# Expert down-projection lag shortened by one tick; packing-buffer zeroing and layer-norm constant halving moved within set-up

A Trainium2 kernel in raw Bass, reviewed for correctness before it was run.

## The reference

~~~python
import numpy as np
import jax
import jax.numpy as jnp
def _softmax(x, axis=-1):
    return jax.nn.softmax(x, axis=axis)
def _gelu(x):
    return jax.nn.gelu(x, approximate=True)
def _silu(x):
    return jax.nn.silu(x)
def _sigmoid(x):
    return jax.nn.sigmoid(x)
def _layernorm(x, axis=-1, eps=1e-05):
    m = jnp.mean(x, axis=axis, keepdims=True)
    v = jnp.var(x, axis=axis, keepdims=True)
    return (x - m) / jnp.sqrt(v + eps)
def _scatter_add(tgt, idx, src, axis=0):
    return tgt.at[idx].add(src)
def _segment_sum(src, seg, n):
    return jax.ops.segment_sum(src, seg, n)
kernel_name = 'mk_macaron_d1_jaxref_r8_dacf1b'
def setup_inputs(seed: int=0):
    np.random.seed(seed)
    _w = jnp.asarray
    def _L0_attn_setup():
        import jax, jax.numpy as jnp
        import numpy as np
        D_MODEL = 128
        NUM_HEADS = 16
        SEG = 64
        DIL = 4
        HEAD_DIM = D_MODEL // NUM_HEADS
        key = jax.random.key(seed)
        ks = jax.random.split(key, 5)
        B, S = (4, 512)
        sc = D_MODEL ** (-0.5)
        def w(k):
            return jax.random.normal(k, (D_MODEL, D_MODEL), jnp.float32) * sc
        z = jnp.zeros((D_MODEL,), jnp.float32)
        return {'x': jax.random.normal(ks[0], (B, S, D_MODEL), jnp.float32), 'Wq': w(ks[1]), 'bq': z, 'Wk': w(ks[2]), 'bk': z, 'Wv': w(ks[3]), 'bv': z, 'Wo': w(ks[4]), 'bo': z}
    _L0_attn_in = _L0_attn_setup()
    def _L0_ffn_setup():
        import jax, jax.numpy as jnp
        import numpy as np
        DIM, HEADS, EXPERTS, DFF = (128, 16, 8, 512)
        EPS = 1e-05
        def layernorm(x, g, b):
            mu = jnp.mean(x, -1, keepdims=True)
            var = jnp.mean(jnp.square(x - mu), -1, keepdims=True)
            return (x - mu) * jax.lax.rsqrt(var + EPS) * g + b
        key = jax.random.key(seed)
        ks = jax.random.split(key, 12)
        s = lambda d: 1.0 / np.sqrt(d)
        return {'x': jax.random.normal(ks[0], (2, 256, DIM), jnp.float32), 'conv_w': jax.random.normal(ks[1], (DIM, DIM, 3), jnp.float32) * s(DIM * 3), 'conv_b': jnp.zeros((DIM,), jnp.float32), 'wqkv': jax.random.normal(ks[2], (3 * DIM, DIM), jnp.float32) * s(DIM), 'bqkv': jnp.zeros((3 * DIM,), jnp.float32), 'wo': jax.random.normal(ks[3], (DIM, DIM), jnp.float32) * s(DIM), 'bo': jnp.zeros((DIM,), jnp.float32), 'ln1_g': jnp.ones((DIM,), jnp.float32), 'ln1_b': jnp.zeros((DIM,), jnp.float32), 'gate_w': jax.random.normal(ks[4], (DIM, EXPERTS), jnp.float32) * s(DIM), 'gate_b': jnp.zeros((EXPERTS,), jnp.float32), 'w1': jax.random.normal(ks[5], (EXPERTS, DIM, DFF), jnp.float32) * s(DIM), 'b1': jnp.zeros((EXPERTS, DFF), jnp.float32), 'w2': jax.random.normal(ks[6], (EXPERTS, DFF, DIM), jnp.float32) * s(DFF), 'b2': jnp.zeros((EXPERTS, DIM), jnp.float32), 'ln2_g': jnp.ones((DIM,), jnp.float32), 'ln2_b': jnp.zeros((DIM,), jnp.float32)}
    _L0_ffn_in = _L0_ffn_setup()
    _d = {'L0_attn_x': _L0_attn_in['x'], 'L0_attn_Wq': _L0_attn_in['Wq'], 'L0_attn_bq': _L0_attn_in['bq'], 'L0_attn_Wk': _L0_attn_in['Wk'], 'L0_attn_bk': _L0_attn_in['bk'], 'L0_attn_Wv': _L0_attn_in['Wv'], 'L0_attn_bv': _L0_attn_in['bv'], 'L0_attn_Wo': _L0_attn_in['Wo'], 'L0_attn_bo': _L0_attn_in['bo'], 'L0_ffn_conv_w': _L0_ffn_in['conv_w'], 'L0_ffn_conv_b': _L0_ffn_in['conv_b'], 'L0_ffn_wqkv': _L0_ffn_in['wqkv'], 'L0_ffn_bqkv': _L0_ffn_in['bqkv'], 'L0_ffn_wo': _L0_ffn_in['wo'], 'L0_ffn_bo': _L0_ffn_in['bo'], 'L0_ffn_ln1_g': _L0_ffn_in['ln1_g'], 'L0_ffn_ln1_b': _L0_ffn_in['ln1_b'], 'L0_ffn_gate_w': _L0_ffn_in['gate_w'], 'L0_ffn_gate_b': _L0_ffn_in['gate_b'], 'L0_ffn_w1': _L0_ffn_in['w1'], 'L0_ffn_b1': _L0_ffn_in['b1'], 'L0_ffn_w2': _L0_ffn_in['w2'], 'L0_ffn_b2': _L0_ffn_in['b2'], 'L0_ffn_ln2_g': _L0_ffn_in['ln2_g'], 'L0_ffn_ln2_b': _L0_ffn_in['ln2_b']}
    _x0 = _d['L0_attn_x']
    _d['L0_attn_x'] = jax.random.normal(jax.random.fold_in(jax.random.key(seed), 1), (8, 512, 128), dtype=_x0.dtype)
    del _x0
    return _d
def reference(L0_attn_x, L0_attn_Wq, L0_attn_bq, L0_attn_Wk, L0_attn_bk, L0_attn_Wv, L0_attn_bv, L0_attn_Wo, L0_attn_bo, L0_ffn_conv_w, L0_ffn_conv_b, L0_ffn_wqkv, L0_ffn_bqkv, L0_ffn_wo, L0_ffn_bo, L0_ffn_ln1_g, L0_ffn_ln1_b, L0_ffn_gate_w, L0_ffn_gate_b, L0_ffn_w1, L0_ffn_b1, L0_ffn_w2, L0_ffn_b2, L0_ffn_ln2_g, L0_ffn_ln2_b):
    def _L0_attn_ref(x, Wq, bq, Wk, bk, Wv, bv, Wo, bo):
        import jax, jax.numpy as jnp
        import numpy as np
        D_MODEL = 128
        NUM_HEADS = 16
        SEG = 64
        DIL = 4
        HEAD_DIM = D_MODEL // NUM_HEADS
        B, S, D = x.shape
        H, hd, seg, r = (NUM_HEADS, HEAD_DIM, SEG, DIL)
        scaling = hd ** (-0.5)
        Q = x @ Wq + bq
        K = x @ Wk + bk
        V = x @ Wv + bv
        pad = -S % seg
        if pad:
            Q = jnp.pad(Q, ((0, 0), (0, pad), (0, 0)))
            K = jnp.pad(K, ((0, 0), (0, pad), (0, 0)))
            V = jnp.pad(V, ((0, 0), (0, pad), (0, 0)))
        n = (S + pad) // seg
        sd = seg // r
        def split(t):
            return t.reshape(B, n, sd, r, H, hd)
        offs = jnp.arange(H) % r
        hidx = jnp.arange(H)
        Qs = split(Q)[:, :, :, offs, hidx, :]
        Ks = split(K)[:, :, :, offs, hidx, :]
        Vs = split(V)[:, :, :, offs, hidx, :]
        scores = jnp.einsum('bnshd,bnshd->bnsh', Qs, Ks) * scaling
        probs = jax.nn.softmax(scores, axis=2)
        attn = probs[..., None] * Vs
        out = jnp.zeros((B, n, sd, r, H, hd), x.dtype)
        out = out.at[:, :, :, offs, hidx, :].set(attn)
        out = out.reshape(B, n * seg, D)[:, :S]
        return out @ Wo + bo
    def _L0_ffn_ref(x, conv_w, conv_b, wqkv, bqkv, wo, bo, ln1_g, ln1_b, gate_w, gate_b, w1, b1, w2, b2, ln2_g, ln2_b):
        import jax, jax.numpy as jnp
        import numpy as np
        DIM, HEADS, EXPERTS, DFF = (128, 16, 8, 512)
        EPS = 1e-05
        def layernorm(x, g, b):
            mu = jnp.mean(x, -1, keepdims=True)
            var = jnp.mean(jnp.square(x - mu), -1, keepdims=True)
            return (x - mu) * jax.lax.rsqrt(var + EPS) * g + b
        B, S, D = x.shape
        H, dh = (HEADS, D // HEADS)
        xt = jnp.transpose(x, (0, 2, 1))
        xt = jax.lax.conv_general_dilated(xt, conv_w, (1,), [(1, 1)], dimension_numbers=('NCH', 'OIH', 'NCH'))
        x = jnp.transpose(xt + conv_b[None, :, None], (0, 2, 1))
        qkv = x @ wqkv.T + bqkv
        q, k, v = jnp.split(qkv, 3, axis=-1)
        q = q.reshape(B, S, H, dh).transpose(0, 2, 1, 3)
        k = k.reshape(B, S, H, dh).transpose(0, 2, 1, 3)
        v = v.reshape(B, S, H, dh).transpose(0, 2, 1, 3)
        scores = jnp.einsum('bhqd,bhkd->bhqk', q, k) / jnp.sqrt(jnp.float32(dh))
        attn = jax.nn.softmax(scores, axis=-1)
        ctx = jnp.einsum('bhqk,bhkd->bhqd', attn, v)
        ctx = ctx.transpose(0, 2, 1, 3).reshape(B, S, D)
        attn_out = ctx @ wo.T + bo
        x = layernorm(x + attn_out, ln1_g, ln1_b)
        probs = jax.nn.softmax(x @ gate_w + gate_b, axis=-1)
        h = jax.nn.relu(jnp.einsum('bsd,edf->bsef', x, w1) + b1)
        y = jnp.einsum('bsef,efd->bsed', h, w2) + b2
        moe_out = jnp.einsum('bse,bsed->bsd', probs, y)
        x = layernorm(x + moe_out, ln2_g, ln2_b)
        return x
    x = L0_attn_x
    x = x + 0.5 * _L0_ffn_ref(_layernorm(x, axis=-1), L0_ffn_conv_w, L0_ffn_conv_b, L0_ffn_wqkv, L0_ffn_bqkv, L0_ffn_wo, L0_ffn_bo, L0_ffn_ln1_g, L0_ffn_ln1_b, L0_ffn_gate_w, L0_ffn_gate_b, L0_ffn_w1, L0_ffn_b1, L0_ffn_w2, L0_ffn_b2, L0_ffn_ln2_g, L0_ffn_ln2_b)
    x = x + _L0_attn_ref(_layernorm(x, axis=-1), L0_attn_Wq, L0_attn_bq, L0_attn_Wk, L0_attn_bk, L0_attn_Wv, L0_attn_bv, L0_attn_Wo, L0_attn_bo)
    x = x + 0.5 * _L0_ffn_ref(_layernorm(x, axis=-1), L0_ffn_conv_w, L0_ffn_conv_b, L0_ffn_wqkv, L0_ffn_bqkv, L0_ffn_wo, L0_ffn_bo, L0_ffn_ln1_g, L0_ffn_ln1_b, L0_ffn_gate_w, L0_ffn_gate_b, L0_ffn_w1, L0_ffn_b1, L0_ffn_w2, L0_ffn_b2, L0_ffn_ln2_g, L0_ffn_ln2_b)
    return x
_drawn_inputs = setup_inputs
def setup_inputs(seed=0):
    import zlib
    import numpy as np
    out = dict(_drawn_inputs(seed))
    spreads = {'L0_attn_bq': (0.0, 2.0),
     'L0_attn_bk': (0.0, 0.8),
     'L0_attn_bv': (0.0, 0.8),
     'L0_attn_bo': (0.0, 0.1),
     'L0_ffn_conv_b': (0.0, 0.1),
     'L0_ffn_bqkv': (0.0, 0.1),
     'L0_ffn_bo': (0.0, 0.1),
     'L0_ffn_ln1_g': (1.0, 0.2),
     'L0_ffn_ln1_b': (0.0, 0.1),
     'L0_ffn_gate_b': (0.0, 0.417),
     'L0_ffn_b1': (0.0, 0.354),
     'L0_ffn_b2': (0.0, 0.269),
     'L0_ffn_ln2_g': (1.0, 0.2),
     'L0_ffn_ln2_b': (0.0, 0.1)}
    factors = {}
    for name, (base, spread) in spreads.items():
        noise = np.random.default_rng([zlib.crc32(name.encode()), seed]).standard_normal(out[name].shape)
        drawn = base * np.exp(spread * noise) if base else spread * noise
        out[name] = jnp.asarray(drawn.astype(out[name].dtype))
    for name, factor in factors.items():
        out[name] = (out[name] * factor).astype(out[name].dtype)
    return out
~~~

## The kernel before

This version passed the check below.

Parts that the change does not touch are left out, as marked.

~~~python
from contextlib import ExitStack
import numpy as np
import concourse.bass as bass
from concourse import mybir
ALU = mybir.AluOpType
ACT = mybir.ActivationFunctionType
AX = mybir.AxisListType
F32 = mybir.dt.float32
F32R = mybir.dt.float32r
BF16 = mybir.dt.bfloat16
B, S, D = 8, 512, 128
H, DH = 16, 8
E, FF = 8, 512
TC = S // 128
FC = FF // 128
G, HG = 4, 4
SEG, DIL = 64, 4
EPS = 1e-5
SCALE = float(DH) ** -0.5
UNITS = 2 * B
PART_OF_ROW = ((0, 0, 0, 1, 1, 2), (0, 1, 2, 0, 1, 0))
PAIRS = len(PART_OF_ROW[0])
SCORE_ROWS = 96
MAX_ROW = 96
TWO_ONES = float(np.array([0x3F803F80], np.uint32).view(np.float32)[0])
TICKS = 64
P2_AT = 24
PV_LAG = 5
EXPERTS_AT = 112
DOWN_LAG = 7
RING = 4
GATE_RING = 4
MID_FIRST = 6
class Unit:
    def __init__(self, number, parity):
        self.n, self.parity = number, parity
    def count(self, per_unit, k):
        return per_unit * self.n + k
def wait(eng, sem, value):
    if isinstance(value, int) and value <= 0:
        return
    eng.wait_ge(sem, value)
def macaron(nc, x, Wq, bq, Wk, bk, Wv, bv, Wo, bo, conv_w, conv_b, wqkv, bqkv, wo, bo2, ln1_g, ln1_b,
            gate_w, gate_b, w1, b1, w2, b2, ln2_g, ln2_b, out):
    with ExitStack() as ctx:
        def sb(name, shape, dt=F32):
            return ctx.enter_context(nc.sbuf_tensor(name, shape, dt))
        def psum(name):
            return ctx.enter_context(nc.psum_tensor(name, [128, 512], F32))
        def sem(name):
            return ctx.enter_context(nc.semaphore(name))
        score1 = [psum("score1a"), psum("score1b")]
        score2 = [psum("score2a"), psum("score2b")]
        ctx_ps = psum("ctx_ps")
        hid_ps = psum("hid_ps")
        y_ps = psum("y_ps")
        misc = psum("misc")
        w1h, w1l = sb("w1h", [128, E * FF], F32R), sb("w1l", [128, E * FF], F32R)
        w2h, w2l = sb("w2h", [128, E * FC, D], F32R), sb("w2l", [128, E * FC, D], F32R)
        gws = sb("gws", [128, E])
        cwh, cwl = sb("cwh", [128, 3, D], F32R), sb("cwl", [128, 3, D], F32R)
        qkh, qkl = sb("qkh", [128, 2, D], F32R), sb("qkl", [128, 2, D], F32R)
        wvT, woT = sb("wvT", [128, D]), sb("woT", [128, D])
        mwh, mwl = sb("mwh", [128, 3, D], F32R), sb("mwl", [128, 3, D], F32R)
        mwo = sb("mwo", [128, D])
        NV = E * FC + 8 + E
        cols = sb("cols", [128, NV])
        (V_CONV, V_BQ, V_BK, V_G1, V_B1, V_MBQ, V_MBK, V_MBV) = range(E * FC, E * FC + 8)
        V_B2 = E * FC + 8
        names = ["bv_b", "bo_b", "g2_b", "b2_b", "mbo_b"]
        bv_b, bo_b, g2_b, b2_b, mbo_b = (sb(n, [128, D]) for n in names)
        gb_b = sb("gb_b", [128, E])
        ident, heads8 = sb("ident", [128, 128]), sb("heads8", [128, 128])
        dil_mask = sb("dil_mask", [128, DIL])
        minus_half, eps_t = sb("minus_half", [128, TC]), sb("eps_t", [128, TC])
        resid = sb("resid", [128, S])
        f_xn = sb("f_xn", [128, S])
        xh, xl = sb("xh", [128, S + 2], F32R), sb("xl", [128, S + 2], F32R)
        ch, cl = sb("ch", [128, S], F32R), sb("cl", [128, S], F32R)
        conv = [sb(f"conv{p}", [128, S]) for p in range(2)]
        parts = [sb("q_parts", [128, 3, S], BF16), sb("k_parts", [128, 3, S], BF16)]
        rest = sb("rest", [128, S])
        Qp, Kp = sb("Qp", [128, H, S], BF16), sb("Kp", [128, H, S], BF16)
        V = [sb(f"V{p}", [128, TC, H, DH + 1]) for p in range(2)]
        negmax = sb("negmax", [128, 2, HG * TC])
        m_parts, m_rest = sb("m_parts", [HG * TC, 3, 128], BF16), sb("m_rest", [HG * TC, 128])
        probs = sb("probs", [128, 2, HG, S])
        ctxT = sb("ctxT", [128, S])
        rden = sb("rden", [128, TC, HG])
        ctxs = sb("ctxs", [128, TC, H, DH])
        x1n = sb("x1n", [128, S])
        x1h, x1l = sb("x1h", [128, S], F32R), sb("x1l", [128, S], F32R)
        lg, lg2, eg = sb("lg", [128, TC, E]), sb("lg2", [128, TC, E]), sb("eg", [128, TC, E])
        gmax, gsum, ginv = sb("gmax", [128, TC]), sb("gsum", [128, TC]), sb("ginv", [128, TC])
        gate = [sb(f"gate{p}", [128, TC, E]) for p in range(2)]
        gateT = sb("gateT", [E, S])
        hid = sb("hid", [128, 2, S])
        hidh, hidl = sb("hidh", [128, RING, S], F32R), sb("hidl", [128, RING, S], F32R)
        gate_b128 = sb("gate_b128", [128, GATE_RING, S])
        gated = sb("gated", [128, S])
        yacc = [sb(f"yacc{p}", [128, S]) for p in range(2)]
        zn = x1n
# ... lines 103 to 105 left out
        NSG = S // SEG
# ... lines 107 to 116 left out
        dram = [nc.dram_tensor(f"{n}_dram", [3, H, DH, S], BF16).ap() for n in ("q_parts", "k_parts")]
        stream = nc.dram_tensor("stream_dram", [B, S, D], F32).ap()
        gate_dram = nc.dram_tensor("gate_dram", [E, S], F32).ap()
        s = {}
        for n in """
            ld_x ld_vec ld_small ld_conv ld_qkv ld_wo ld_mid ld_bc
            zero_v k_zero pack_zero ident0 ident_ready held_dve held_sp heads0 heads1 heads_ready mask_ready g2_half
            set_vT set_cols set_cT set_ch set_cl set_qT set_qh set_ql set_oT set_mh set_ml
            set_wh set_wl
# ... lines 126 to 147 left out
        LAST_UNIT = UNITS - 1
# ... lines 149 to 172 left out
        def run(eng, iteration):
# ... lines 174 to 179 left out
            for i in (14, 15, 16, 17):
                iteration(i, i % 2, i)
        def walk(i, parity, i0, unit_tick, mid_tick=None):
            for t in range(TICKS):
                if mid_tick and in_iteration(i0, "mid"):
# ... lines 185 to 201 left out
        SPLIT_EVERY = TICKS // (2 * E)
        NM_AT = {17 + 16 * g: g for g in range(G)}
        CTX_AT = {44 + 16 * g: g for g in range(G)}
        LOADS_AT = {-16: 0, -6: 1, 9: 2, 25: 3}
        block = ctx.enter_context(nc.Block())
        @block.sync
        def _(sp):
# ... lines 209 to 223 left out
            for k, v in enumerate((Wq, Wk, Wv)):
                load(mws[:, k, :], v, "ld_mid")
            for dst, v in ((bv_b, bqkv[2 * D:3 * D]), (bo_b, bo2), (g2_b, ln2_g),
                           (b2_b, ln2_b), (mbo_b, bo)):
                load(dst[:], v.partition_broadcast(128), "ld_bc")
            load(gb_b[:], gate_b.partition_broadcast(128), "ld_bc")
            load(mwo[:], Wo, "ld_small")
            load(gws[:], gate_w, "ld_small")
# ... lines 232 to 235 left out
            def tick(T, u, t, i, i0):
# ... lines 237 to 241 left out
                if T in LOADS_AT:
                    g = LOADS_AT[T]
                    wait_sp(s["parts_out"], u.count(32, 32))
                    wait_sp(s["a_s2"], (u.n - 1) * 64 + 16 * g + 16)
                    wait_sp(s["pack_zero"], 2)
                    wait_sp(s["pack_in"], u.count(192 * G, 192 * g))
                    hs = slice(g * HG, (g + 1) * HG)
                    for k, packed in ((0, Qp), (1, Kp)):
                        for row, part in enumerate(PART_OF_ROW[k]):
                            sp.dma_start(packed[row * DH:(row + 1) * DH, hs, :],
                                         dram[k][part, hs, :, :].rearrange("h d q -> d h q"))\
                                .then_inc(s["pack_in"], 16)
                if T - 2 in NM_AT:
                    g = NM_AT[T - 2]
                    wait_sp(s["a_m3"], u.count(4, g + 1))
                    wait_sp(s["pack_zero"], 2)
                    for part in range(3):
                        sp.dma_start(Qp[MAX_ROW + part:MAX_ROW + part + 1, g * HG:(g + 1) * HG, :],
                                     m_parts[:, part, :]).then_inc(s["a_m_in"], 16)
                if T == 119:
                    wait_sp(s["c_prTs"], u.count(1, 1))
                    wait_sp(s["gate_in"], u.count(32, 0))
                    sp.dma_start(gate_dram, gateT[:]).then_inc(s["gate_out"], 16)
                for half, at in ((0, 120), (1, 151)):
                    if T == at:
                        es = slice(half * GATE_RING, (half + 1) * GATE_RING)
                        wait_sp(s["gate_out"], u.count(16, 16))
                        wait_sp(s["y_gated"], u.count(8, half * GATE_RING))
                        if i0 < 2:
                            sp.wait_ge(s["set_wl"], 2 * E)
                        wait_sp(s["gate_in"], u.count(32, 16 * half))
                        sp.dma_start(gate_b128[:], gate_dram[es].partition_broadcast(128))\
                            .then_inc(s["gate_in"], 16)
                if T == 18 - TICKS and i0 >= 0:
                    wait_sp(s["f_xT"], u.count(1, 0))
                    if i0 < MID_FIRST:
                        sp.dma_start(chunks(f_xn), rows_of(x, u.n % B)).then_inc(s["f_in"], 16)
                    else:
                        sp.wait_ge(s["ld_x"], 16)
                        wait_sp(s["m_stored"], (u.n - (B - 2)) * 16)
                        sp.dma_start(chunks(f_xn), rows_of(stream, u.n % B)).then_inc(s["f_in"], 16)
                if T == 180:
                    wait_sp(s["e_stored"], u.count(16, 0))
                    if i0 > MID_FIRST:
                        wait_sp(s["m_stored"], ended_mids(i, i0) * 16 + 16)
                    src = rows_of(x, u.n % B) if i0 < MID_FIRST else rows_of(stream, u.n % B)
                    sp.dma_start(chunks(resid), src).then_inc(s["e_in"], 16)
                if T == 191:
                    wait_sp(s["e_x"], u.count(1, 1))
                    sp.dma_start(rows_of(out, u.n % B), chunks(resid)).then_inc(s["e_stored"], 16)
            def ended_mids(i, i0):
                return i - MID_FIRST + 1 if i0 < MID_FIRST + B else B
            def mid(t, b, i, i0):
                if t == 0:
                    wait_sp(s["e_stored"], (b.n + 1) * 16)
                    wait_sp(s["m_out"], b.count(1, 0))
                    sp.dma_start(chunks(m_xn), rows_of(out, b.n % B)).then_inc(s["m_in"], 16)
                if t == 20:
                    wait_sp(s["e_stored"], (i - 2) * 16)
                    sp.dma_start(chunks(resid), rows_of(out, b.n % B)).then_inc(s["m_in2"], 16)
                if t == 30:
                    wait_sp(s["m_x"], b.count(1, 1))
                    sp.dma_start(rows_of(stream, b.n % B), chunks(resid)).then_inc(s["m_stored"], 16)
            sp.sem_inc(s["m_stored"], 16)
            run(sp, lambda i, p, i0: walk(i, p, i0, tick, mid))
            sp.wait_ge(s["e_stored"], 16 * UNITS)
        @block.gpsimd
        def _(pool):
            pool.memset(ident[:], 0.0).then_inc(s["ident0"], 1)
            pool.wait_ge(s["ident0"], 1)
            pool.affine_select(out=ident[:], in_=ident[:], compare_op=ALU.not_equal, fill=1.0, base=0,
                               pattern=[[-1, 128]], channel_multiplier=1).then_inc(s["ident_ready"], 1)
            pool.memset(Qp[:].bitcast(F32), 0.0).then_inc(s["pack_zero"], 1)
            pool.memset(minus_half[:], -0.5).then_inc(s["heads0"], 1)
            pool.memset(eps_t[:], EPS).then_inc(s["heads0"], 1)
            pool.memset(heads8[:], 1.0).then_inc(s["heads0"], 1)
            pool.wait_ge(s["heads0"], 3)
            blocks = heads8[:].rearrange("p (h d) -> p h d", d=DH)
            pool.affine_select(out=blocks, in_=blocks, compare_op=ALU.is_ge, fill=0.0, base=0,
                               pattern=[[-DH, H], [0, DH]], channel_multiplier=1).then_inc(s["heads1"], 1)
            pool.wait_ge(s["heads1"], 1)
            pool.affine_select(out=blocks, in_=blocks, compare_op=ALU.is_ge, fill=0.0, base=DH - 1,
                               pattern=[[DH, H], [0, DH]], channel_multiplier=-1).then_inc(s["heads_ready"], 1)
            pool.wait_ge(s["ld_bc"], 16 * 6)
            pool.tensor_scalar(g2_b[:], g2_b[:], 0.5, None, ALU.mult).then_inc(s["g2_half"], 1)
            pool.tensor_scalar(b2_b[:], b2_b[:], 0.5, None, ALU.mult).then_inc(s["g2_half"], 1)
            def load_expert(k):
                src = w1[k] if k < E else w2[k - E].rearrange("(f p) d -> p f d", p=128)
                dst, loaded, _ = staged(k)
                if k >= E:
                    dst = dst.rearrange("p (f d) -> p f d", f=FC)
                if k >= GATE_RING:
                    pool.wait_ge(s["set_wl"], k + 1 - GATE_RING)
                pool.dma_start(dst, src).then_inc(loaded, 16)
            for k in range(GATE_RING):
                load_expert(k)
            def inv_std(key, n):
                _, mv, ve, rs = ln[key]
                wait(pool, s[f"{key}_mv"], n + 1)
                pool.tensor_tensor(ve[:], mv[:, :, 1], eps_t[:], ALU.add).then_inc(s[f"{key}_ve"], 1)
                wait(pool, s[f"{key}_ve"], n + 1)
                pool.tensor_tensor(ve[:], ve[:], minus_half[:], ALU.pow).then_inc(s[f"{key}_rs"], 1)
            def per_chunk(v):
                return v[:].unsqueeze(1).to_broadcast([128, TC, D])
            def tick(T, u, t, i, i0):
                if i0 == 0 and T == t and t % SPLIT_EVERY == 0:
                    k = t // SPLIT_EVERY
                    high, low = split_of(k)
                    pool.wait_ge(s["set_wh"], k + 1)
                    pool.tensor_tensor(low, staged(k)[0], high.bitcast(F32), ALU.subtract).then_inc(s["set_wl"], 1)
                if i0 == 0 and T == t and t % SPLIT_EVERY == 1 and t // SPLIT_EVERY + GATE_RING < 2 * E:
                    load_expert(t // SPLIT_EVERY + GATE_RING)
                if T == 22 - TICKS:
                    inv_std("f", u.n)
                if T == 100:
                    inv_std("c", u.n)
                m = T - EXPERTS_AT - 1
                if 0 <= m < 64 and m % 2 == 0 and not is_last(T, t, i0):
                    n = m // 2
                    wait(pool, s["h_hi"], u.count(32, n + 1))
                    wait(pool, s["y_mm"], u.count(32, n + 1 - RING))
                    pool.tensor_tensor(hidl[:, n % RING, :], hid[:, n % 2, :], hidh[:, n % RING, :].bitcast(F32),
                                       ALU.subtract).then_inc(s["h_lo"], 1)
                m = T - EXPERTS_AT - DOWN_LAG - 7
                if 0 <= m < 64 and m % 8 == 0:
                    e = m // 8
                    wait(pool, s["y_gated"], u.count(8, e + 1))
                    wait(pool, s["y_acc"], u.count(8, e))
                    ya = yacc[u.parity]
                    pool.tensor_tensor(ya[:], ya[:], gated[:], ALU.add).then_inc(s["y_acc"], 1)
                if T == 185:
                    inv_std("e", u.n)
                if T == 187:
                    wait(pool, s["e_zn"], u.count(1, 1))
                    wait(pool, s["g2_half"], 2)
                    pool.tensor_tensor(zn[:].rearrange("p (c d) -> p c d", c=TC),
                                       zn[:].rearrange("p (c d) -> p c d", c=TC), per_chunk(g2_b), ALU.mult)\
                        .then_inc(s["e_zg"], 1)
                    wait(pool, s["e_zg"], u.count(1, 1))
                    pool.tensor_tensor(zn[:].rearrange("p (c d) -> p c d", c=TC),
                                       zn[:].rearrange("p (c d) -> p c d", c=TC), per_chunk(b2_b), ALU.add)\
                        .then_inc(s["e_zb"], 1)
            def mid(t, b, i, i0):
                if t == 4:
                    inv_std("m", b.n)
            run(pool, lambda i, p, i0: walk(i, p, i0, tick, mid))
        @block.scalar
        def _(act):
            def set_up():
                act.wait_ge(s["set_cT"], 1)
                act.activation(cwh[:].rearrange("p j o -> p (j o)"), turned_conv[:, 0:3 * D], ACT.Copy)\
                    .then_inc(s["set_ch"], 1)
                act.wait_ge(s["set_qT"], 1)
                act.activation(qkh[:].rearrange("p j o -> p (j o)"), turned_qkv[:, 0:2 * D], ACT.Copy)\
                    .then_inc(s["set_qh"], 1)
                act.wait_ge(s["set_cols"], 1)
            def tick(T, u, t, i, i0):
                if i0 == 0 and T == t and t % SPLIT_EVERY == 0:
                    k = t // SPLIT_EVERY
                    src, loaded, value = staged(k)
                    act.wait_ge(loaded, value)
                    act.activation(split_of(k)[0], src, ACT.Copy).then_inc(s["set_wh"], 1)
                if T == 26 - TICKS:
                    wait(act, s["f_xT"], u.count(1, 1))
                    wait(act, s["f_conv"], u.count(1, 0))
                    if in_iteration(i0, "mid"):
                        wait(act, s["m_v"], i - MID_FIRST + 1)
                    wait(act, s["zero_v"], 1)
                    act.activation(xh[:, 1:S + 1], misc[:], ACT.Copy).then_inc(s["f_xh"], 1)
                    if i0 < 0:
                        set_up()
                if T == 36 - TICKS:
                    wait(act, s["f_conv"], u.count(1, 1))
                    wait(act, s["f_qk"], u.count(2, 0))
                    act.activation(ch[:], misc[:], ACT.Identity, bias=col(V_CONV)).then_inc(s["f_ch"], 1)
                    wait(act, s["c_x1"], u.n - 1)
                    act.activation(conv[u.parity][:], misc[:], ACT.Identity, bias=col(V_CONV))\
                        .then_inc(s["f_c"], 1)
                for k, at, bias in ((0, 38 - TICKS, V_BQ), (1, 41 - TICKS, V_BK)):
                    if T == at:
                        wait(act, s["f_qk"], u.count(2, k + 1))
                        wait(act, s["parts_out"], u.count(32, 0))
                        act.activation(parts[k][:, 0, :], misc[:], ACT.Identity, bias=col(bias))\
                            .then_inc(s["f_p1"], 1)
                    if T == at + 1:
                        wait(act, s["f_r1"], u.count(2, k + 1))
                        act.activation(parts[k][:, 1, :], rest[:], ACT.Copy).then_inc(s["f_p2"], 1)
                        if i0 < 0 and k == 1:
                            act.wait_ge(s["ld_mid"], 48)
                            act.activation(mwh[:], mws, ACT.Copy).then_inc(s["set_mh"], 1)
                if T in NM_AT:
                    g = NM_AT[T]
                    wait(act, s["a_nmT"], u.count(4, g + 1))
                    wait(act, s["a_m_in"], u.count(48 * G, 48 * g))
                    act.activation(m_parts[:, 0, :], misc[0:HG * TC, 0:128], ACT.Copy).then_inc(s["a_m1"], 1)
                if T - 1 in NM_AT:
                    g = NM_AT[T - 1]
                    wait(act, s["a_r1"], u.count(4, g + 1))
                    act.activation(m_parts[:, 1, :], m_rest[:], ACT.Copy).then_inc(s["a_m2"], 1)
                if P2_AT <= T < P2_AT + 64:
                    n, j = divmod(T - P2_AT, HG)
                    wait(act, s["a_s2"], u.count(64, T - P2_AT + 1))
                    wait(act, s["a_pv"], u.count(16, n - 1))
                    act.activation(probs[:, n % 2, j, :], score2[(T - P2_AT) % 2][:], ACT.Exp, scale=SCALE)\
                        .then_inc(s["a_exp"], 1)
                if T - 42 in (0, 16, 32, 48):
                    g = (T - 42) // 16
                    wait(act, s["a_pv"], u.count(16, 4 * g + 4))
                    wait(act, s["a_ctxT"], u.count(4, g))
                    wait(act, s["c_x1"], u.n)
                    act.activation(ctxT[:], ctx_ps[:], ACT.Copy).then_inc(s["a_ctx"], 1)
                if T == 95:
                    wait(act, s["c_cT"], u.count(1, 1))
                    act.activation(ctxT[:], misc[:], ACT.Copy).then_inc(s["c_cTs"], 1)
                if T == 110:
                    wait(act, s["c_xnT"], u.count(1, 1))
                    wait(act, s["h_mm"], u.count(32, 0))
                    act.activation(x1h[:], misc[:], ACT.Identity, bias=col(V_B1), scale=col(V_G1))\
                        .then_inc(s["c_x1h"], 1)
                if T == 115:
                    wait(act, s["c_lg2"], u.count(1, 1))
                    act.activation(eg[:], lg2[:], ACT.Exp).then_inc(s["c_eg"], 1)
                if T == 118:
                    wait(act, s["c_prT"], u.count(1, 1))
                    wait(act, s["gate_out"], u.count(16, 0))
                    act.activation(gateT[:], misc[0:E, :], ACT.Copy).then_inc(s["c_prTs"], 1)
                m = T - EXPERTS_AT
                if 0 <= m < 64 and m % 2 == 0:
                    n = m // 2
                    wait(act, s["h_mm"], u.count(32, n + 1))
                    wait_lo(act, u, n - 1, is_last(T, t, i0))
                    act.activation(hid[:, n % 2, :], hid_ps[:], ACT.Relu, bias=col(n)).then_inc(s["h_full"], 1)
                if T == 183:
                    wait(act, s["e_T"], u.count(1, 1))
                    if i0 < UNITS + 1:
                        wait(act, s["c_xnT"], u.n + 2)
                    act.activation(zn[:], misc[:], ACT.Copy).then_inc(s["e_t"], 1)
            def mid(t, b, i, i0):
                if t == 8:
                    wait(act, s["m_xT"], b.count(1, 1))
                    wait(act, s["f_conv"], i + 1)
                    act.activation(mxh, misc[:], ACT.Copy).then_inc(s["m_xh"], 1)
                if t == 10:
                    wait(act, s["m_q"], b.count(1, 1))
                    act.activation(mq[:], misc[:], ACT.Identity, bias=col(V_MBQ)).then_inc(s["m_mq"], 1)
                if t == 21:
                    wait(act, s["m_sc"], b.count(1, 1))
                    act.activation(m_xn[:], m_xn[:], ACT.Exp, scale=SCALE).then_inc(s["m_ex"], 1)
            def iteration(i, p, i0):
                if i0 == 0:
                    act.wait_ge(s["set_oT"], 1)
                    act.wait_ge(s["set_ml"], 1)
                walk(i, p, i0, tick, mid)
            run(act, iteration)
        @block.vector
        def _(dve):
            for p in range(2):
                dve.memset(V[p][:], 1.0)
            for z in (xh, xl):
                dve.memset(z[:].bitcast(F32), 0.0)
            dve.memset(ctx_ps[:], 0.0).then_inc(s["zero_v"], 1)
            def set_up():
                dve.wait_ge(s["set_vT"], 1)
                dve.tensor_copy(cols[:], turned_vec[:, 0:NV]).then_inc(s["set_cols"], 1)
                dve.wait_ge(s["set_ch"], 1)
                dve.tensor_tensor(cwl[:].rearrange("p j o -> p (j o)"), turned_conv[:, 0:3 * D],
                                  cwh[:].bitcast(F32).rearrange("p j o -> p (j o)"), ALU.subtract)\
                    .then_inc(s["set_cl"], 1)
                dve.wait_ge(s["set_qh"], 1)
                dve.tensor_tensor(qkl[:].rearrange("p j o -> p (j o)"), turned_qkv[:, 0:2 * D],
                                  qkh[:].bitcast(F32).rearrange("p j o -> p (j o)"), ALU.subtract)
                dve.tensor_copy(wvT[:], turned_qkv[:, 2 * D:3 * D]).then_inc(s["set_ql"], 1)
            def set_up_rest():
                dve.wait_ge(s["set_oT"], 1)
                dve.tensor_copy(woT[:], turned_wo[:, 0:D])
                dve.wait_ge(s["set_mh"], 1)
                dve.tensor_tensor(mwl[:], mws, mwh[:].bitcast(F32), ALU.subtract).then_inc(s["set_ml"], 1)
                dve.wait_ge(s["heads_ready"], 1)
                dve.tensor_reduce(dil_mask[:], heads8[:].rearrange("p (a r d) -> p r a d", r=DIL, d=DH), AX.XY,
                                  ALU.max).then_inc(s["mask_ready"], 1)
                dve.memset(Kp[:].bitcast(F32), 0.0).then_inc(s["k_zero"], 1)
                dve.wait_ge(s["k_zero"], 1)
                dve.memset(Kp[MAX_ROW:MAX_ROW + 3].bitcast(F32), TWO_ONES).then_inc(s["pack_zero"], 1)
                dve.wait_ge(s["ld_bc"], 16 * 6)
            def moments(key, n, src):
                st, mv, _, _ = ln[key]
                for c in range(TC):
                    last = dve.bn_stats(st[:, c, :], src(c))
                last.then_inc(s[f"{key}_bn"], 1)
                wait(dve, s[f"{key}_bn"], n + 1)
                dve.sem_inc(s["held_dve"], 1)
                for c in range(TC):
                    last = dve.bn_aggr(mv[:, c, :], st[:, c, :])
                last.then_inc(s[f"{key}_mv"], 1)
            def normalise(key, n, dst, src, done):
                _, mv, rs, _ = ln[key]
                wait(dve, s[f"{key}_rs"], n + 1)
                for c in range(TC):
                    last = dve.tensor_scalar(chunk(dst, c), src(c), mv[:, c, 0:1], rs[:, c:c + 1],
                                             ALU.subtract, ALU.mult)
                last.then_inc(s[done], 1)
            def tick(T, u, t, i, i0):
                m = T - EXPERTS_AT - 1
                if 0 <= m < 64 and m % 2 == 0:
                    n = m // 2
                    wait(dve, s["h_full"], u.count(32, n + 1))
                    wait(dve, s["y_mm"], u.count(32, n + 1 - RING))
                    dve.tensor_copy(hidh[:, n % RING, :], hid[:, n % 2, :]).then_inc(s["h_hi"], 1)
                    if is_last(T, t, i0):
                        wait(dve, s["h_hi"], u.count(32, n + 1))
                        dve.tensor_tensor(hidl[:, n % RING, :], hid[:, n % 2, :],
                                          hidh[:, n % RING, :].bitcast(F32), ALU.subtract).then_inc(s["h_lo_last"], 1)
                m = T - EXPERTS_AT - DOWN_LAG - 6
                if 0 <= m < 64 and m % 8 == 0:
                    e = m // 8
                    wait(dve, s["y_mm"], u.count(32, 4 * e + 4))
                    wait(dve, s["gate_in"], u.count(32, 16 * (e // GATE_RING + 1)))
                    wait(dve, s["y_acc"], u.count(8, e))
                    dve.scalar_tensor_tensor(out=gated[:], in0=y_ps[:], scalar=col(V_B2 + e),
                                             in1=gate_b128[:, e % GATE_RING, :], op0=ALU.add, op1=ALU.mult)\
                        .then_inc(s["y_gated"], 1)
                if T == 184:
                    wait(dve, s["e_t"], u.count(1, 1))
                    moments("e", u.n, lambda c: chunk(zn, c))
                if T == 186:
                    normalise("e", u.n, zn, lambda c: chunk(zn, c), "e_zn")
                if T == 190:
                    wait(dve, s["e_zb"], u.count(1, 1))
                    wait(dve, s["e_in"], u.count(16, 16))
                    dve.tensor_tensor(resid[:], resid[:], zn[:], ALU.add).then_inc(s["e_x"], 1)
                if 0 <= T < 64:
                    h, qc = divmod(T, TC)
                    g = h // HG
                    wait(dve, s["a_s1"], u.count(64, T + 1))
                    if T % 16 == 0:
                        wait(dve, s["a_nmT"], u.count(4, g - 1))
                    dve.tensor_reduce(negmax[:, g % 2, T % 16:T % 16 + 1], score1[T % 2][:], AX.X, ALU.max,
                                      negate=True).then_inc(s["a_max"], 1)
                if T in NM_AT:
                    g = NM_AT[T]
                    wait(dve, s["a_m1"], u.count(4, g + 1))
                    dve.tensor_tensor(m_rest[:], misc[0:HG * TC, 0:128], m_parts[:, 0, :], ALU.subtract)\
                        .then_inc(s["a_r1"], 1)
                if T - 1 in NM_AT:
                    g = NM_AT[T - 1]
                    wait(dve, s["a_m2"], u.count(4, g + 1))
                    dve.tensor_tensor(m_parts[:, 2, :], m_rest[:], m_parts[:, 1, :], ALU.subtract)\
                        .then_inc(s["a_m3"], 1)
                if T in CTX_AT:
                    g = CTX_AT[T]
                    turned = misc[:].rearrange("p (c j r) -> p c j r", c=TC, j=HG)
                    wait(dve, s["a_ctxT"], u.count(4, g + 1))
                    wait(dve, s["c_cT"], u.count(1, 0))
                    dve.reciprocal(rden[:], turned[:, :, :, DH]).then_inc(s["a_rden"], 1)
                    wait(dve, s["a_rden"], u.count(4, g + 1))
                    dve.tensor_tensor(ctxs[:, :, g * HG:(g + 1) * HG, :], turned[:, :, :, 0:DH],
                                      rden[:].unsqueeze(3).to_broadcast([128, TC, HG, DH]), ALU.mult)\
                        .then_inc(s["a_norm"], 1)
                if T == 98:
# ... lines 601 to 611 left out
                if T == 110:
                    wait(dve, s["c_x1h"], u.count(1, 1))
                    wait(dve, s["e_T"], u.n - 1)
                    dve.tensor_scalar(yacc[u.parity][:], misc[:], col(V_G1), col(V_B1), ALU.mult, ALU.add)\
                        .then_inc(s["c_x1f"], 1)
                if T == 111:
# ... lines 618 to 630 left out
                if T == 116:
# ... lines 632 to 636 left out
                    dve.tensor_tensor(gate[u.parity][:], eg[:], ginv[:].unsqueeze(2).to_broadcast([128, TC, E]),
                                      ALU.mult).then_inc(s["c_pr"], 1)
                if T == 21 - TICKS:
                    wait(dve, s["f_in"], u.count(16, 16))
# ... lines 641 to 678 left out
            def mid(t, b, i, i0):
# ... lines 680 to 687 left out
                if t == 14:
                    wait(dve, s["m_k"], b.count(1, 1))
                    wait(dve, s["m_mq"], b.count(1, 1))
                    dve.scalar_tensor_tensor(out=mq[:], in0=misc[:], scalar=col(V_MBK), in1=mq[:],
                                             op0=ALU.add, op1=ALU.mult).then_inc(s["m_qk"], 1)
                if t == 20:
                    wait(dve, s["m_s"], b.count(1, 1))
# ... lines 695 to 698 left out
                if t == 22:
# ... lines 700 to 705 left out
                    dve.tensor_tensor(mwt[:], minv[:], dil_mask[:].unsqueeze(1).to_broadcast([128, NSG, DIL]),
                                      ALU.mult).then_inc(s["m_wt"], 1)
                if t == 22:
                    wait(dve, s["m_wt"], b.count(1, 1))
                    dve.tensor_tensor(by_offset(m_xn[:]), by_offset(m_xn[:]), over_steps(mwt), ALU.mult)\
                        .then_inc(s["m_w"], 1)
                if t == 23:
                    wait(dve, s["m_v"], b.count(1, 1))
                    wait(dve, s["m_w"], b.count(1, 1))
                    dve.scalar_tensor_tensor(out=m_xn[:], in0=misc[:], scalar=col(V_MBV), in1=m_xn[:],
                                             op0=ALU.add, op1=ALU.mult).then_inc(s["m_o"], 1)
                if t == 27:
                    wait(dve, s["m_out"], b.count(1, 1))
# ... lines 719 to 728 left out
        def _(pe):
# ... lines 730 to 749 left out
            def tick(T, u, t, i, i0):
# ... lines 751 to 825 left out
                if P2_AT <= T < P2_AT + 64:
# ... lines 827 to 831 left out
                    wait(pe, s["a_exp"], u.count(64, k - 1))
                    pe.matmul(score2[k % 2][:], Kp[:, g * HG + j, kc * 128:(kc + 1) * 128],
                              Qp[:, g * HG + j, :], start=True, stop=True).then_inc(s["a_s2"], 1)
                if 0 <= T < 64:
# ... lines 836 to 839 left out
                    pe.matmul(score1[T % 2][:], Qp[0:SCORE_ROWS, h, qc * 128:(qc + 1) * 128],
                              Kp[0:SCORE_ROWS, h, :], start=True, stop=True).then_inc(s["a_s1"], 1)
                k = T - P2_AT - PV_LAG
                if 0 <= k < 64 and k % HG == 0:
# ... lines 844 to 856 left out
                if 0 <= m < 64 and m % 2 == 0:
# ... lines 858 to 864 left out
                    three(hid_ps[:], w1h[:, w], w1l[:, w], x1h[:], x1l[:]).then_inc(s["h_mm"], 1)
                m = T - EXPERTS_AT - DOWN_LAG
                if 0 <= m < 64 and m % 2 == 0:
                    n = m // 2
# ... lines 869 to 899 left out
_INS = ["L0_attn_x", "L0_attn_Wq", "L0_attn_bq", "L0_attn_Wk", "L0_attn_bk", "L0_attn_Wv", "L0_attn_bv",
# ... lines 901 to 903 left out
def kernel(**inputs):
# ... lines 905 to 908 left out
    for name in _INS:
        a = np.ascontiguousarray(inputs[name])
        arrays[f"in_{name}"] = a
        args.append(nc.dram_tensor(f"in_{name}", a.shape, mybir.dt.from_np(a.dtype), kind="ExternalInput").ap())
    args.append(nc.dram_tensor("out", (B, S, D), F32, kind="ExternalOutput").ap())
# ... lines 914 to 916 left out
~~~

## The change

The change tightens the software pipeline of a macaron block. The second expert matmul follows the first by six ticks instead of seven, and the gating multiply and the accumulation move with it. At start-up the Vector engine fills `Kp` while it would otherwise wait for the first loads. GpSimd starts the expert weight loads and the first inverse deviation before it halves `g2_b` and `b2_b`, which are not needed until the end of the first unit.

~~~diff
--- before.py
+++ after.py
@@ -26,9 +26,9 @@
 TICKS = 64
 P2_AT = 24
 PV_LAG = 5
 EXPERTS_AT = 112
-DOWN_LAG = 7
+DOWN_LAG = 6
 RING = 4
 GATE_RING = 4
 MID_FIRST = 6
 class Unit:
@@ -321,11 +321,8 @@
                                pattern=[[-DH, H], [0, DH]], channel_multiplier=1).then_inc(s["heads1"], 1)
             pool.wait_ge(s["heads1"], 1)
             pool.affine_select(out=blocks, in_=blocks, compare_op=ALU.is_ge, fill=0.0, base=DH - 1,
                                pattern=[[DH, H], [0, DH]], channel_multiplier=-1).then_inc(s["heads_ready"], 1)
-            pool.wait_ge(s["ld_bc"], 16 * 6)
-            pool.tensor_scalar(g2_b[:], g2_b[:], 0.5, None, ALU.mult).then_inc(s["g2_half"], 1)
-            pool.tensor_scalar(b2_b[:], b2_b[:], 0.5, None, ALU.mult).then_inc(s["g2_half"], 1)
             def load_expert(k):
                 src = w1[k] if k < E else w2[k - E].rearrange("(f p) d -> p f d", p=128)
                 dst, loaded, _ = staged(k)
                 if k >= E:
@@ -352,8 +349,12 @@
                 if i0 == 0 and T == t and t % SPLIT_EVERY == 1 and t // SPLIT_EVERY + GATE_RING < 2 * E:
                     load_expert(t // SPLIT_EVERY + GATE_RING)
                 if T == 22 - TICKS:
                     inv_std("f", u.n)
+                    if i0 < 0:
+                        pool.wait_ge(s["ld_bc"], 16 * 6)
+                        pool.tensor_scalar(g2_b[:], g2_b[:], 0.5, None, ALU.mult).then_inc(s["g2_half"], 1)
+                        pool.tensor_scalar(b2_b[:], b2_b[:], 0.5, None, ALU.mult).then_inc(s["g2_half"], 1)
                 if T == 100:
                     inv_std("c", u.n)
                 m = T - EXPERTS_AT - 1
                 if 0 <= m < 64 and m % 2 == 0 and not is_last(T, t, i0):
@@ -499,8 +500,11 @@
                 dve.memset(V[p][:], 1.0)
             for z in (xh, xl):
                 dve.memset(z[:].bitcast(F32), 0.0)
             dve.memset(ctx_ps[:], 0.0).then_inc(s["zero_v"], 1)
+            dve.memset(Kp[:].bitcast(F32), 0.0).then_inc(s["k_zero"], 1)
+            dve.wait_ge(s["k_zero"], 1)
+            dve.memset(Kp[MAX_ROW:MAX_ROW + 3].bitcast(F32), TWO_ONES).then_inc(s["pack_zero"], 1)
             def set_up():
                 dve.wait_ge(s["set_vT"], 1)
                 dve.tensor_copy(cols[:], turned_vec[:, 0:NV]).then_inc(s["set_cols"], 1)
                 dve.wait_ge(s["set_ch"], 1)
@@ -518,11 +522,8 @@
                 dve.tensor_tensor(mwl[:], mws, mwh[:].bitcast(F32), ALU.subtract).then_inc(s["set_ml"], 1)
                 dve.wait_ge(s["heads_ready"], 1)
                 dve.tensor_reduce(dil_mask[:], heads8[:].rearrange("p (a r d) -> p r a d", r=DIL, d=DH), AX.XY,
                                   ALU.max).then_inc(s["mask_ready"], 1)
-                dve.memset(Kp[:].bitcast(F32), 0.0).then_inc(s["k_zero"], 1)
-                dve.wait_ge(s["k_zero"], 1)
-                dve.memset(Kp[MAX_ROW:MAX_ROW + 3].bitcast(F32), TWO_ONES).then_inc(s["pack_zero"], 1)
                 dve.wait_ge(s["ld_bc"], 16 * 6)
             def moments(key, n, src):
                 st, mv, _, _ = ln[key]
                 for c in range(TC):
~~~

## The check

The check is the build for the chip, then a run in the instruction-level simulator with its race detector on. The run must end, and the outputs must be finite and agree with the reference within bounds. The ways it can end:

A. it passes
B. a data race: two accesses to the same memory (SBUF, PSUM or DRAM) that nothing orders, a PSUM bank conflict among them
C. a semaphore race: a wait that different increments can meet, or an increment or clear that is not ordered with a wait and can change what the wait sees
D. deadlock or hang: instructions wait on each other for ever, whether the build finds the cycle, the simulator stops, or the run times out
E. NaN or inf turns up in an output or on the way
F. wrong values: finite, but they differ from the reference by more than the check allows
G. a read of memory that was never written or still holds another tile's data, or an access out of bounds
H. the build refuses the kernel: no space, an operand or instruction that the hardware rules do not allow, or a check of the builder such as low-precision accumulation
I. the chip stops the program with an error

## The review, before the run

**Schedule after `DOWN_LAG = 6`.**
- Up matmul n and its Relu are at T=112+2n.
- `hidh` and `hidl` n are written at 113+2n.
- Down matmul n moves from 119+2n to 118+2n.
- Gating of expert e moves to 124+8e, and the `yacc` add to 125+8e.

**Hidden ring (`RING = 4`).** Down n reads slot n%4, produced at 113+2n, five ticks earlier. The slot is rewritten at 121+2n, behind `wait(..., s["y_mm"], u.count(32, n + 1 - RING))` on both DVE and Pool. For n=4 that wait needs down 0, which PE issues at T=118, before T=121. Across units, n=0 of the next unit needs down 28 of this one. That down is at T=174, which is the next unit's T=110, before its T=113.

**`y_ps`.** DVE reads it after `y_mm` reaches 4e+4, meaning down 4e+3 at T=118+8e+6=124+8e, the same tick as the gating. PE's next accumulation starts at 126+8e, two ticks after the gating, the same spacing as before. The PE wait on `y_gated` is not shown, but nothing in it should depend on the lag. `hid_ps` and `y_ps` are separate banks.

**Deadlock.** Up and down matmuls now share even ticks, and gating moves to even ticks.
- At T=124+8e PE issues up 6+4e, which should need Relu 5+4e (T=122+8e). That Relu needs `hidl` 3+4e (T=119+8e).
- Down 4e+3 needs `hidl` from T=119+8e.
- No PE work ahead of that down needs a later DVE instruction of the same unit.
- Gating now coincides with the `CTX_AT` ticks of other units (t=44, 60, 12, 28). All engines go through the same `walk`, so waits still point backwards.
- Pool at 125+8e does `hidl` 6+4e, then `yacc` e. Both depend on DVE work no later than that tick.

**Gate broadcast.** The second half at T=151 waits for four `y_gated`, the fourth now at T=148. Expert 4 needs it at T=156. The first half at T=120 precedes T=124. `gated` is protected by `wait(dve, s["y_acc"], u.count(8, e))`.

**Last unit.** `is_last` takes T, t and i0, which suffices to identify the unit. Shifting T inside a unit should not change which low-part semaphore is used.

**`Kp` fill.** This deserves the least trust, because the staging aliases are not shown. If `mws` or a raw weight lay in `Kp`, an early memset would race its load. The visible evidence is against that. Act waits for `set_oT` and `set_ml` at the start of iteration 0, which fits staging in a buffer that Act overwrites (`probs` or the split weights). Act does not write `Kp`.

The two memsets remain ordered by `dve.wait_ge(s["k_zero"], 1)`. The Trainium skill's VectorE page says that same-engine order alone does not make dependent accesses safe, and this wait was kept. `pack_zero` still gets one increment from Pool and one from DVE, and SP waits for both before filling either packed buffer.

**Halving.** `if i0 < 0` runs in the single set-up iteration, with six `ld_bc` loads and a wait for 96. The two increments of `g2_half` precede Pool's own wait for 2 at T=187, the only visible reader of these constants. DVE keeps its own `ld_bc` wait in `set_up_rest`, so its bias rows do not rely on Pool. SP issues the loads in its prologue, and no wait on Pool is visible there.

**Earlier expert loads.** Four loads go to four slots, apparently of `gate_b128`. The removed `ld_bc` wait never protected those slots. Later loads wait for `set_wl`, and SP's broadcast waits for `2 * E`.

**Numerics, shapes, build.** Operands, accumulation order and access patterns are unchanged. The partition-96 memset is the old instruction. `Kp` is fully written before any use, so no uninitialised read appears.

Chances: A 85%, B 6%, C 1%, D 4%, E 0.5%, F 1.5%, G 1%, H 0.5%, I 0.5%.

Forecast: A

## The result

The version passed the check.

## Which parts matter

Each of these was run through the same check:

- the change without its part at lines 325 to 327 (from `pool.wait_ge(s["ld_bc"], 16 * 6)`) of the kernel before: gave wrong values ("output 0 (8, 512, 128): relative error 3.503e-01 (under 2e-2 is asked for); farthest at (6, 247, 26): -3.962761878967285 for -7.278087615966797")
- the change without its part at lines 503 to 503 (from `def set_up():`) of the kernel before: deadlocked ("DeadlockException: Deadlock detected! / simulate(): machine quiescent with 57 timeline(s) still parked — deadlock: /   core 0 I-11445: parked on DeviceAcquire { device: Engine { engine: PE, component: WAIT_STAGE }, role: OTHER, parts: DeviceParts { mask: 65535, mode: 0 } }")
- the change without its part at lines 522 to 524 (from `dve.memset(Kp[:].bitcast(F32), 0.0).then_inc(s["k_zero"], 1)`) of the kernel before: failed with a data race ("RaceCondition: Single-core race (core 0) / WRITE(Kp) without proper synchronization with prior op WRITE(Kp) which is DVE instruction #33, but this WRITE is only synchronized with DVE instructions through #28. / Prior Instruction I-7158 : DVE Memset out=[dt.float32@Kp_set:[[4096, 128], [1, 4096]]] mode=Const constant=0  update:S[k_zero]++1")

## Why

The change has two halves: blocks of set-up work moved between places, and a lag shortened by one tick. The three runs with a part left out decide the first half. For the second there is only the full pass and the arithmetic on the visible lines.

**Halving happens once.** `pool.tensor_scalar(g2_b[:], g2_b[:], 0.5, None, ALU.mult)` is not safe to repeat. With the prologue copy also kept, both constants are halved twice and become a quarter. `g2_half` then reaches 4, so `wait(pool, s["g2_half"], 2)` still passes. Nothing stops, and the run gave a relative error of 3.503e-01. In the passing version `if i0 < 0` gives one halving. It comes before Pool's wait at `T == 187` and after `pool.wait_ge(s["ld_bc"], 16 * 6)`, which is the full count of six loads.

**Kp is filled exactly once.** `wait_sp(s["pack_zero"], 2)` needs one increment from Pool's `Qp` memset and one from DVE's row memset.

- **Neither DVE copy present.** SP's waiter stands in `tick`, under `if T in LOADS_AT`, first met at T=-16. Pool's increment stands before it, in Pool's prologue. No second increment stands anywhere, so SP waits for an event that no engine will produce. This run deadlocked. The message names PE, which by this reading is parked further down the chain. Its own wait is not shown.
- **Both DVE copies present.** The early full memset has already raised `k_zero` to 1, so the second `dve.wait_ge(s["k_zero"], 1)` is met at once and no longer orders the second full memset before the second row memset. The run reported a race of two writes to `Kp`. The prior one is the full-width memset, 4096 words on 128 partitions, named as DVE instruction #33. Only five memsets stand before the early copy in DVE's block, so #33 fits the later copy. The printed message does not name the second write. The later row memset fits.

With one copy, the wait orders the zeroing before `TWO_ONES`, and both precede SP's loads into `Kp`. The pass under the race detector found no unordered conflict between the early memset and whatever else uses that memory.

**The lag.**
- **Ring.** Ring slot n%4 is written at T=113+2n, read by the down matmul at 118+2n and rewritten at 121+2n. The rewrite is behind `wait(..., s["y_mm"], u.count(32, n + 1 - RING))`.
- **Gating.** Gating of expert e is at 124+8e, the tick of down matmul 4e+3, and waits for `u.count(32, 4 * e + 4)`. The add is at 125+8e and waits for `y_gated`.
- **Gate broadcast.** The second gate broadcast, at T=151, follows the fourth gating at 148 and precedes the fifth at 156.

These waits name the data, not the tick, so the lag mostly moves where instructions stand in each queue. A slip to check for is moving PE's downs without the readers. Here the ticks of PE's downs, Vector's gating and GpSimd's add all derive from `DOWN_LAG`. SP's broadcasts at 120 and 151 and the closing steps from 183 stand at fixed ticks.

**Not settled.** No run leaves out the lag alone or tries a lag other than the old 7 and the new 6. Leaving out only the new Pool block was not run. By reading, Pool would then stop at its own `g2_half` wait. The PE body around the down matmuls is not printed.

## On a chip

The pass shows order and values in the simulator; whether the shorter lag or the earlier fills save time on a chip is not shown. The Trainium skill's VectorE page reports stale reads on trn2 between consecutive Vector operations with no semaphore. The `k_zero` wait between the two `Kp` memsets is therefore worth keeping there too, though that page measured reads after writes and not two writes.

## The review in hindsight

The forecast was right. The deciding steps were concrete ones. The `k_zero` wait had moved together with its memsets, `pack_zero` still got "one increment from Pool and one from DVE", and the halving sat in a block run once. All three runs with a part left out fail at exactly these places: a missing increment, a stale wait and a doubled multiplication. The ring, gating and broadcast ticks were worked out with numbers and agree with the visible lines.

The least-trusted place, a staging buffer aliased to `Kp`, was argued from indirect signs because the lines are left out. The pass closes it.

One small weakness is that "No PE work ahead of that down needs a later DVE instruction of the same unit" is asserted without a line to show it. The PE body is left out, so this could only have been marked as open.

## What to carry to other kernels

When a block that raises a semaphore is moved, check that the old copy is gone and the new one is present. Neither copy starves a counted wait, and two copies can let an early increment satisfy a wait meant for the later one. In-place updates such as a halving need the same count, because a "greater or equal" wait does not notice a second run; here the symptom was wrong values. When a pipeline lag changes, recompute write, read and rewrite ticks for each ring slot, and find the semaphore wait behind each read and rewrite, since ticks order nothing between engines. Check that the engines that must move together derive their ticks from the same constant, and recheck the ticks written as plain numbers.
